# A change to a kernel

A Trainium2 kernel in Tile. Each change is traced through the code before it is run; then its result is given, and at the end why.

## The reference

~~~python
import numpy as np
import jax
import jax.numpy as jnp
def _softmax(x, axis=-1):
    return jax.nn.softmax(x, axis=axis)
def _gelu(x):
    return jax.nn.gelu(x, approximate=True)
def _silu(x):
    return jax.nn.silu(x)
def _sigmoid(x):
    return jax.nn.sigmoid(x)
def _layernorm(x, axis=-1, eps=1e-5):
    m = jnp.mean(x, axis=axis, keepdims=True)
    v = jnp.var(x, axis=axis, keepdims=True)
    return (x - m) / jnp.sqrt(v + eps)
def _scatter_add(tgt, idx, src, axis=0):
    return tgt.at[idx].add(src)
def _segment_sum(src, seg, n):
    return jax.ops.segment_sum(src, seg, n)
kernel_name = 'mk_adj_preln_d2_adj_512_f8782f'
def setup_inputs(seed: int = 0):
    np.random.seed(seed)
    _w = jnp.asarray
    def _rec_inputs():
        import jax
        import jax.numpy as jnp
        _gk = jax.random.key(seed)
        x = -0.0005207 + 1.001 * jax.random.normal(jax.random.fold_in(_gk, 1), (4096, 512), jnp.float32)
        _a = jax.random.bernoulli(jax.random.fold_in(_gk, 2), 0.000976562, (4096, 4096))
        _a = jnp.logical_or(_a, jnp.swapaxes(_a, -1, -2))
        _a = jnp.logical_or(_a, jnp.eye(4096, dtype=bool))
        adj = _a.astype(jnp.int32)
        return x, adj
    x, adj = _rec_inputs()
    def _L0_gnn_setup():
        import jax, jax.numpy as jnp
        import numpy as np
        N = 4096
        IN_FEAT = 512
        EMBED = 512
        HEADS = 8
        HEAD_DIM = EMBED // HEADS
        SCALING = HEAD_DIM ** (-0.5)
        key = jax.random.key(seed)
        ks = jax.random.split(key, 7)
        x = jax.random.normal(ks[0], (N, IN_FEAT), dtype=jnp.float32)
        adj = jax.random.randint(ks[1], (N, N), 0, 2, dtype=jnp.int32)
        s = 0.04
        WQ = jax.random.normal(ks[2], (EMBED, IN_FEAT), dtype=jnp.float32) * s
        WK = jax.random.normal(ks[3], (EMBED, IN_FEAT), dtype=jnp.float32) * s
        WV = jax.random.normal(ks[4], (EMBED, IN_FEAT), dtype=jnp.float32) * s
        we = jax.random.normal(ks[5], (1, HEAD_DIM), dtype=jnp.float32) * 0.1
        be = jnp.zeros((1,), dtype=jnp.float32)
        return {'x': x, 'adj': adj, 'WQ': WQ, 'WK': WK, 'WV': WV, 'we': we, 'be': be}
    _L0_gnn_all = _L0_gnn_setup()
    _L0_gnn_in = {k: v for k, v in _L0_gnn_all.items() if k in ('WQ', 'WK', 'WV', 'we', 'be', )}
    del _L0_gnn_all
    def _L1_gnn_setup():
        import jax, jax.numpy as jnp
        import numpy as np
        N, D_IN, D_OUT = (8192, 512, 512)
        key = jax.random.key(seed)
        ks = jax.random.split(key, 8)
        scale_in = 1.0 / np.sqrt(D_IN)
        scale_cat = 1.0 / np.sqrt(2 * D_OUT)
        return {'x': jax.random.normal(ks[0], (N, D_IN), dtype=jnp.float32), 'adj': jax.random.randint(ks[1], (N, N), 0, 2, dtype=jnp.int32), 'W_self': jax.random.uniform(ks[2], (D_IN, D_OUT), jnp.float32, -scale_in, scale_in), 'b_self': jax.random.uniform(ks[3], (D_OUT,), jnp.float32, -scale_in, scale_in), 'W_nb': jax.random.uniform(ks[4], (D_IN, D_OUT), jnp.float32, -scale_in, scale_in), 'b_nb': jax.random.uniform(ks[5], (D_OUT,), jnp.float32, -scale_in, scale_in), 'W_comb': jax.random.uniform(ks[6], (2 * D_OUT, D_OUT), jnp.float32, -scale_cat, scale_cat), 'b_comb': jax.random.uniform(ks[7], (D_OUT,), jnp.float32, -scale_cat, scale_cat)}
    _L1_gnn_all = _L1_gnn_setup()
    _L1_gnn_in = {k: v for k, v in _L1_gnn_all.items() if k in ('W_self', 'b_self', 'W_nb', 'b_nb', 'W_comb', 'b_comb', )}
    del _L1_gnn_all
    return {
        "x": x,
        "adj": adj,
        "L0_gnn_WQ": _L0_gnn_in["WQ"],
        "L0_gnn_WK": _L0_gnn_in["WK"],
        "L0_gnn_WV": _L0_gnn_in["WV"],
        "L0_gnn_we": _L0_gnn_in["we"],
        "L0_gnn_be": _L0_gnn_in["be"],
        "L1_gnn_W_self": _L1_gnn_in["W_self"],
        "L1_gnn_b_self": _L1_gnn_in["b_self"],
        "L1_gnn_W_nb": _L1_gnn_in["W_nb"],
        "L1_gnn_b_nb": _L1_gnn_in["b_nb"],
        "L1_gnn_W_comb": _L1_gnn_in["W_comb"],
        "L1_gnn_b_comb": _L1_gnn_in["b_comb"],
    }
def reference(x, adj, L0_gnn_WQ, L0_gnn_WK, L0_gnn_WV, L0_gnn_we, L0_gnn_be, L1_gnn_W_self, L1_gnn_b_self, L1_gnn_W_nb, L1_gnn_b_nb, L1_gnn_W_comb, L1_gnn_b_comb):
    import jax
    import jax.numpy as jnp
    def _L0_gnn_ref(x, adj, WQ, WK, WV, we, be):
        import jax, jax.numpy as jnp
        import numpy as np
        N = 4096
        IN_FEAT = 512
        EMBED = 512
        HEADS = 8
        HEAD_DIM = EMBED // HEADS
        SCALING = HEAD_DIM ** (-0.5)
        n = x.shape[0]
        Q = (x @ WQ.T).reshape(n, HEADS, HEAD_DIM).transpose(1, 0, 2)
        K = (x @ WK.T).reshape(n, HEADS, HEAD_DIM).transpose(1, 0, 2)
        V = (x @ WV.T).reshape(n, HEADS, HEAD_DIM).transpose(1, 0, 2)
        energy = Q @ we.T + be
        attn = jnp.einsum('hqd,hkd->hqk', Q, K) * SCALING + energy
        attn = attn + jnp.where(adj > 0, 0.0, -jnp.inf)
        attn = jax.nn.softmax(attn, axis=-1)
        hard = (attn == jnp.max(attn, axis=-1, keepdims=True)).astype(jnp.float32) / HEADS
        out = jnp.einsum('hqk,hkd->hqd', hard, V)
        return out.transpose(1, 0, 2).reshape(n, EMBED)
    def _L1_gnn_ref(x, adj, W_self, b_self, W_nb, b_nb, W_comb, b_comb):
        import jax, jax.numpy as jnp
        import numpy as np
        N, D_IN, D_OUT = (8192, 512, 512)
        mask = (adj > 0).astype(x.dtype)
        deg = jnp.sum(mask, axis=1, keepdims=True)
        agg = mask @ x / jnp.maximum(deg, 1.0)
        self_f = x @ W_self + b_self
        nb_f = agg @ W_nb + b_nb
        combined = jnp.concatenate([self_f, nb_f], axis=-1)
        out = combined @ W_comb + b_comb
        return jax.nn.relu(out)
    h = jnp.maximum(_layernorm(x, axis=-1), 0.0)
    x = x + _L0_gnn_ref(h, adj, L0_gnn_WQ, L0_gnn_WK, L0_gnn_WV, L0_gnn_we, L0_gnn_be)
    h = jnp.maximum(_layernorm(x, axis=-1), 0.0)
    x = x + _L1_gnn_ref(h, adj, L1_gnn_W_self, L1_gnn_b_self, L1_gnn_W_nb, L1_gnn_b_nb, L1_gnn_W_comb, L1_gnn_b_comb)
    return x
_drawn_inputs = setup_inputs
def setup_inputs(seed=0):
    import zlib
    import numpy as np
    out = dict(_drawn_inputs(seed))
    spreads = {}
    factors = {'L1_gnn_b_self': 8.0, 'L1_gnn_b_nb': 7.842, 'L1_gnn_b_comb': 4.748}
    for name, (base, spread) in spreads.items():
        noise = np.random.default_rng([zlib.crc32(name.encode()), seed]).standard_normal(out[name].shape)
        drawn = base * np.exp(spread * noise) if base else spread * noise
        out[name] = jnp.asarray(drawn.astype(out[name].dtype))
    for name, factor in factors.items():
        out[name] = (out[name] * factor).astype(out[name].dtype)
    return out
~~~

## The kernel

This version passes the check below. Parts that the changes do not touch are left out, as marked.

~~~python
from contextlib import ExitStack
import concourse.bass as bass
import concourse.tile as tile
from concourse import mybir
from concourse.bass import ds, ts
from concourse.masks import make_identity
from concourse._compat import with_exitstack
F32 = mybir.dt.float32
BF16 = mybir.dt.bfloat16
I32 = mybir.dt.int32
AF = mybir.ActivationFunctionType
ALU = mybir.AluOpType
AX = mybir.AxisListType
PSUM = bass.MemoryType.PSUM
DRAM = bass.MemoryType.DRAM
P = 128
D = 512
NC = D // P
H = 8
HD = D // H
# ... lines 21 to 23 left out
TIE = -(2.0**-25)
def layernorm(nc, pool, x, xn, n):
    st = pool.tile([P, n, 6], F32, tag="ln_st", name="ln_st")
# ... lines 27 to 69 left out
):
    nc = tc.nc
    N = x.shape[0]
    KT = N // P
    TB = 4
# ... lines 75 to 81 left out
    QCH = 1024
    dram = ctx.enter_context(tc.tile_pool(name="dram", bufs=1, space=DRAM))
# ... lines 84 to 94 left out
    with ExitStack() as l0:
# ... lines 96 to 99 left out
        with ExitStack() as pa:
# ... lines 101 to 103 left out
            psm = pa.enter_context(tc.tile_pool(name="psm", bufs=4, space=PSUM))
# ... lines 105 to 126 left out
            for b in range(NB):
# ... lines 128 to 140 left out
                for w_s, isq in ((wq_s, True), (wk_s, False)):
                    for e in range(NC):
                        pm = psm.tile([P, TB * P], F32, tag="pm", name="pm")
# ... lines 144 to 166 left out
                for t in range(TB):
                    pm = psm.tile([P, H, HD], F32, tag="pm", name="pv")
# ... lines 169 to 176 left out
                    for g in range(2):
                        dst = vS[:, b * TB + t] if g == 0 else vst[:, t]
# ... lines 179 to 196 left out
        with ExitStack() as pb:
            bp = pb.enter_context(tc.tile_pool(name="b", bufs=2))
            b3 = pb.enter_context(tc.tile_pool(name="b3", bufs=3))
# ... lines 200 to 202 left out
            def load_tile(g, qt):
# ... lines 204 to 208 left out
                for j in range(N // QCH):
                    at = b3.tile([P, QCH], I32, tag="adj", name="adj")
# ... lines 211 to 228 left out
            def compare(u, s, hf):
                S, m = u["S"][s], u["m"][s]
# ... lines 231 to 235 left out
            def scores(u, j):
                g, qt, pr = u["at"]
# ... lines 238 to 256 left out
            def rowmax(u, hf):
                for s in range(2):
                    S, m = u["S"][s], u["m"][s]
# ... lines 260 to 283 left out
            def values(u, k, hT):
                g, qt, pr = u["at"]
                s, gi = divmod(k, NG)
                if gi == 0:
                    u["av"] = ps_a.tile([P, 3 * HD], F32, tag="av", name="av")
                for i in range(G8):
                    kt = gi * G8 + i
                    nc.tensor.matmul(
                        u["av"],
                        hT[:, i, :],
                        vS[:, kt, 2 * pr + s].rearrange("p t d -> p (t d)"),
                        start=(kt == 0),
                        stop=(kt == KT - 1),
                    )
                if gi == NG - 1:
                    nc.vector.tensor_reduce(
                        u["o"][:, ts(2 * pr + s, HD)],
                        u["av"].rearrange("p (t d) -> p d t", t=3),
                        AX.X,
                        ALU.add,
                    )
                    if pr == 1 and s == 1:
                        xo = bp.tile([P, 2 * P], F32, tag="xo", name="xo")
                        nc.vector.scalar_tensor_tensor(
                            xo, u["o"], 1.0 / H, u["xg"], ALU.mult, ALU.add
                        )
                        nc.gpsimd.dma_start(x1_d[ts(qt, P), ts(g, 2 * P)], xo)
            tiles = [(g, qt) for g in range(2) for qt in range(KT)]
# ... lines 312 to 314 left out
            for ti in range(len(tiles) + 1):
                for pr in range(2):
                    u = None
                    if ti < len(tiles):
# ... lines 319 to 324 left out
                        u = {
                            "at": (g, qt, pr), "qT": qT, "xg": xg, "am": am, "o": o,
                            "S": [b3.tile([P, N], F32, tag="S", name="S") for _ in range(2)],
# ... lines 328 to 347 left out
                    if prev is not None:
                        values(prev, NK - 1, hT)
                        pg, pqt, ppr = prev["at"]
# ... lines 351 to 364 left out
    with ExitStack() as l1:
        rp = l1.enter_context(tc.tile_pool(name="l1res", bufs=1))
# ... lines 367 to 371 left out
        R = rp.tile([P, KT, D], F32, tag="R", name="R")
        with ExitStack() as pf:
            fp = pf.enter_context(tc.tile_pool(name="fold", bufs=1))
            pst = pf.enter_context(tc.tile_pool(name="pst1", bufs=2, space=PSUM))
            psm = pf.enter_context(tc.tile_pool(name="psm1", bufs=4, space=PSUM))
            wS = fp.tile([P, NC, D], F32, tag="wS", name="wS")
            wN = fp.tile([P, NC, D], F32, tag="wN", name="wN")
            bb = fp.tile([P, D], F32, tag="bb", name="bb")
            nc.sync.dma_start(bb, bcomb.rearrange("(o d) -> o d", o=1).to_broadcast([P, D]))
            with tc.tile_pool(name="foldtmp", bufs=1) as ft:
                for k, (wT, bias, dst) in enumerate(((wselfT, bself, wS), (wnbT, bnb, wN))):
                    wt = ft.tile([P, NC, D], F32, tag="wt", name="wt")
                    nc.sync.dma_start(wt, wT.rearrange("(c p) f -> p c f", p=P))
                    wc = ft.tile([P, NC, D], F32, tag="wc", name="wc")
# ... lines 386 to 391 left out
                    for i in range(NC):
                        pm = psm.tile([P, D], F32, tag="pm", name="pmw")
# ... lines 394 to 399 left out
                    pm = psm.tile([P, D], F32, tag="pm", name="pmb")
# ... lines 401 to 406 left out
            for qt in range(KT):
# ... lines 408 to 416 left out
                pg = psm.tile([P, D], F32, tag="pm", name="pg")
                pr_ = psm.tile([P, D], F32, tag="pm", name="pr")
# ... lines 419 to 425 left out
        with ExitStack() as pc:
            cp = pc.enter_context(tc.tile_pool(name="c", bufs=3))
            psc = pc.enter_context(tc.tile_pool(name="psc", bufs=2, space=PSUM))
            for qt in range(KT):
                mT = cp.tile([P, KT, P], BF16, tag="mT1", name="mT1")
                nc.sync.dma_start(mT, mT_d[qt])
                x1 = cp.tile([P, D], F32, tag="x1", name="x1")
# ... lines 433 to 441 left out
                nc.vector.scalar_tensor_tensor(
                    y, pa_, rdeg[:, qt : qt + 1], R[:, qt, :], ALU.mult, ALU.add
                )
                nc.vector.scalar_tensor_tensor(y, y, 0.0, x1, ALU.max, ALU.add)
# ... lines 446 to 448 left out
LIST = 24
LEV = 4
BINS = 32
META = 64
M_PEN = LIST
M_DEG = 2 * LIST
M_LN = M_DEG + 1
M_RD = M_LN + 2
# ... lines 457 to 465 stand in the diff
def stats_of(nc, pool, x, mv):
    st = pool.tile([P, 6], F32, tag="st_s", name="st_s")
    nc.vector.bn_stats(st, x)
    nc.vector.bn_aggr(mv, st)
def newton(nc, pool, v, r, n, steps):
    c = pool.tile([P, n], F32, tag="nw_c", name="nw_c")
    for _ in range(steps):
        nc.vector.tensor_tensor(c, r, r, ALU.mult)
        nc.vector.tensor_tensor(c, c, v, ALU.mult)
        nc.vector.tensor_scalar(c, c, -0.5, 1.5, ALU.mult, ALU.add)
        nc.vector.tensor_tensor(r, r, c, ALU.mult)
@with_exitstack
def sparse_path(
    ctx, tc, x, adj, wqT, wkT, wvT, we, be, wselfT, bself, wnbT, bnb, wcomb, bcomb, out
):
    nc = tc.nc
    N = x.shape[0]
    KT = N // P
# ... lines 484 to 494 stand in the diff
    identb = cp.tile([P, P], BF16, tag="sidb", name="sidb")
    beb = cp.tile([P, 1], F32, tag="sbe", name="sbe")
    hio = cp.tile([P, H], F32, tag="hio", name="hio")
    nc.gpsimd.iota(hio, [[1, H]], base=0, channel_multiplier=0, allow_small_or_imprecise_dtypes=True)
# ... lines 499 to 506 left out
    perm = cp.tile([P, KT], I32, tag="perm", name="perm")
    sidx = cp.tile([P, KT, LIST], I32, tag="sidx", name="sidx")
    smeta = cp.tile([P, KT, 8], F32, tag="smeta", name="smeta")
    cnts = cp.tile([P, KT], F32, tag="cnts", name="cnts")
    bb = cp.tile([P, D], F32, tag="sbb", name="sbb")
    wp = ctx.enter_context(tc.tile_pool(name="sw", bufs=1))
    EARLY_V = list(range(1, KT - 1, 2))
    late_v = [t for t in range(KT) if t not in EARLY_V]
    RING = 3
    room = wp.tile([P, KT * D], F32, tag="hT_R", name="hTall")
    def hT(t):
        k = RING + late_v0.index(t) if t in late_v0 else EARLY_V.index(t) % RING
        return room[:, ts(k, D)].rearrange("p (c q) -> p c q", q=P)
    late_v0 = list(late_v)
    spare = room[:, (RING + len(late_v)) * D :]
    ws = {}
    def load_w(name, w, tag):
# ... lines 524 to 530 stand in the diff
    with ExitStack() as pa:
        pa.enter_context(tc.manual_schedule())
        lp = pa.enter_context(tc.tile_pool(name="sl", bufs=1))
        li = pa.enter_context(ExitStack())
        ap = li.enter_context(tc.tile_pool(name="sa", bufs=2))
        l3 = pa.enter_context(ExitStack())
        a3 = l3.enter_context(tc.tile_pool(name="sa3", bufs=4))
        pst = pa.enter_context(tc.tile_pool(name="spst", bufs=2, space=PSUM))
        psm = pa.enter_context(tc.tile_pool(name="spsm", bufs=4, space=PSUM))
        psw = pa.enter_context(tc.tile_pool(name="spsw", bufs=2, space=PSUM))
        XB = 4
        st = [dict() for _ in range(KT)]
# ... lines 543 to 546 left out
        def load_adj(t):
            halves = []
            for j in range(2):
                k = (2 * t + j) % 7
                if k < 4:
                    at = a3.tile([P, N // 2], I32, tag="adjt", name="adjt")
                else:
                    at = spare[:, ts(k - 4, N // 2)].bitcast(I32)
# ... lines 555 to 557 left out
        def no_self(t):
            j, c = divmod(t * P, N // 2)
            blk = st[t]["adj"][j][:, c : c + P]
            st[t]["own"] = ap.tile([P, P], I32, tag="own", name="own", bufs=3)
# ... lines 562 to 593 left out
        zero = lp.tile([P, D], F32, tag="s0", name="s0")
        nc.gpsimd.memset(zero, 0.0)
        top = lp.tile([P, KT, LIST], F32, tag="top", name="top")
        degs = lp.tile([P, KT, 2], F32, tag="degs", name="degs")
        selfs = lp.tile([P, KT], F32, tag="selfs", name="selfs")
        slot0 = lp.tile([P, KT], F32, tag="slot0", name="slot0")
        tri = lp.tile([P, P], BF16, tag="tri", name="tri")
        onesb = lp.tile([P, P], BF16, tag="onesb", name="onesb")
        binv = lp.tile([P, BINS, KT], F32, tag="binv", name="binv")
# ... lines 603 to 610 stand in the diff
            nc.gpsimd.iota(
                slot0, [[P, KT]], base=-N, channel_multiplier=1,
                allow_small_or_imprecise_dtypes=True,
            )
# ... lines 615 to 653 left out
        def stats(t):
# ... lines 655 to 671 left out
        def norm(t):
            hn = ap.tile([P, D], F32, tag="hn", name="hn")
# ... lines 674 to 677 left out
            st[t]["hn"] = hn
        def turned(t):
            pt = pst.tile([P, NC, P], F32, tag="pt", name="pt")
            for c in range(NC):
                nc.tensor.transpose(pt[:, c, :], st[t]["hn"][:, ts(c, P)], ident)
            st[t]["pt"] = pt
        def turned_copy(t):
            nc.scalar.copy(hT(t), st[t]["pt"])
        def keys(t):
            st[t]["pk"] = psm.tile([P, D], F32, tag="pm", name="pk")
            project(st[t]["pk"], hT(t), ws["wk"])
        def keys_out(t):
            ks = ap.tile([P, D], F32, tag="ks", name="ks")
            nc.vector.scalar_tensor_tensor(
                ks.rearrange("p (h d) -> p h d", h=H),
# ... lines 693 to 699 stand in the diff
            return pv
# ... lines 701 to 707 stand in the diff
            nc.gpsimd.dma_start(W_d[ts(t, P), :], ww)
        def top24(dst, src, w1, w2):
            nc.vector.max(dst[:, 0:8], src)
            nc.vector.match_replace(w1, dst[:, 0:8], src, 0.0)
            nc.vector.max(dst[:, 8:16], w1)
            nc.vector.match_replace(w2, dst[:, 8:16], w1, 0.0)
            nc.vector.max(dst[:, 16:24], w2)
# ... lines 715 to 719 left out
        NBM = 8
        def decode(t0, n):
            W = n * LIST
            src = top[:, t0 : t0 + n, :].rearrange("p t l -> p (t l)")
            nc.vector.tensor_reduce(flag_col(), top[:, t0 : t0 + n, LIST - 1], AX.X, ALU.max)
# ... lines 725 to 734 left out
            pb = lp.tile([P, NBM * LIST], I32, tag="d_pb", name="d_pb")[:, :W]
# ... lines 736 to 759 left out
            mt = meta[:, t0 : t0 + n, :]
# ... lines 761 to 764 left out
            z = lp.tile([P, NBM, LIST], F32, tag="d_z", name="d_z")[:, :n]
            nc.vector.tensor_scalar(z, lf, 0.0, float(N + 1), ALU.is_le, ALU.mult)
            nc.vector.scalar_tensor_tensor(
                mt[:, :, 1:LIST], lf[:, :, 0 : LIST - 1], -1.0, z[:, :, 0 : LIST - 1],
                ALU.add, ALU.add,
            )
            rd = mt[:, :, M_RD]
            sf = selfs[:, t0 : t0 + n]
            nc.vector.tensor_tensor(rd, mt[:, :, M_DEG], sf, ALU.add)
            nc.vector.tensor_scalar(rd, rd, 1.0, None, ALU.max)
            nc.vector.reciprocal(rd, rd)
            nc.vector.tensor_tensor(mt[:, :, M_RD + 1], rd, sf, ALU.mult)
            yield
            yield
            nc.gpsimd.tensor_tensor(mt[:, :, 0], slot0[:, t0 : t0 + n], sf, ALU.mult)
            nc.gpsimd.tensor_scalar(mt[:, :, 0], mt[:, :, 0], float(N), None, ALU.add)
            pen = mt[:, :, M_PEN : M_PEN + LIST]
# ... lines 782 to 788 stand in the diff
                step(t, *args)
        for t in range(XB):
            stats(t)
        deviations(0)
        norm(0)
        turned(0)
        for t in range(XB, 2 * XB - 1):
            stats(t)
        decoding = None
        def decode_some(n):
            for _ in range(n):
                next(decoding, None)
        FROM_X = KT // 2
        for t in range(KT):
# ... lines 803 to 809 stand in the diff
            on(masks, t, 0)
            on(turned_copy, t)
            on(masks, t, 1)
            on(of_self, t)
            on(norm, t + 1)
            on(keys_out, t - 1)
            if t - 1 in EARLY_V:
                values_out(t - 1, st[t - 1]["pv"], ap, nc.gpsimd)
            on(words_out, t - 2)
            on(pack, t - 1)
            on(keys, t)
            if t in EARLY_V:
                st[t]["pv"] = values(t, psm)
            on(turned, t + 1)
# ... lines 824 to 827 left out
            on(words_top, t - 2)
            on(stats, t + 2 * XB - 1)
            if t % XB == 0 and t + XB < KT:
                deviations(t + XB)
            if t - 1 in BATCHES[1:]:
                if decoding:
                    decode_some(99)
                k = BATCHES.index(t - 1)
                decoding = decode(BATCHES[k - 1], BATCHES[k] - BATCHES[k - 1])
            if decoding:
                decode_some(2 if t < 28 else 4)
        load_w("wq", wqT, "w_a")
# ... lines 840 to 846 stand in the diff
            nc.sync.dma_start(b, bias.rearrange("(c p) -> p c", p=P))
        l3.close()
        fo = pa.enter_context(tc.tile_pool(name="sfo", bufs=3))
        def more_values(n):
            for t in late_v[:n]:
                values_out(t, values(t, psm), fo, nc.scalar)
            del late_v[:n]
# ... lines 854 to 858 left out
        rank = rk.tile([P, KT], I32, tag="rank", name="rank")
        nc.vector.tensor_scalar(rank, degc, float(BINS - 1), None, ALU.min)
        nc.vector.tensor_copy(degc, rank)
        oh = rk.tile([P, BINS, KT], BF16, tag="r_oh", name="r_oh")
        nc.vector.tensor_tensor(
            oh, degc.unsqueeze(1).to_broadcast([P, BINS, KT]), binv, ALU.is_equal
# ... lines 865 to 869 left out
        pts = [psm.tile([P, HF], F32, tag="pm", name="r_pt") for k in range(2)]
# ... lines 871 to 873 left out
        pps = [psm.tile([P, HF], F32, tag="pm", name="r_pp") for k in range(2)]
# ... lines 875 to 916 left out
        pp = psm.tile([P, 2, KT], F32, tag="pm", name="r_pm")
# ... lines 918 to 928 left out
        nc.vector.scalar_tensor_tensor(perm, pp[:, 1, :], float(P), p0, ALU.mult, ALU.add)
    with ExitStack() as pb:
        gp = pb.enter_context(tc.tile_pool(name="sg", bufs=4))
        bp = pb.enter_context(tc.tile_pool(name="sb", bufs=2))
# ... lines 933 to 944 stand in the diff
                nc.gpsimd.memset(gap, 0.0)
            new = nc.gpsimd.indirect_dma_start(
                out=dst, out_offset=bass.IndirectOffsetOnAxis(ap=perm[:, r : r + 1], axis=0),
                in_=src, in_offset=None,
            )
            for old in puts:
                tc.declare_no_dep(new.ins, old.ins, reason="disjoint rows")
            puts.append(new)
            last[0] = new
        puts, last = [], [None]
        gap = cp.tile([P, 1], F32, tag="gap", name="gap")
        def transposed(src):
            pt = pst.tile([P, NC, P], F32, tag="tr", name="tr")
            for c in range(NC):
                nc.tensor.transpose(pt[:, c, :], src[:, ts(c, P)], ident)
# ... lines 960 to 967 stand in the diff
        def query_norm(r):
            s = st[r]
            nc.scalar.copy(smeta[:, r, :], s["km"][:, D + M_DEG : D + M_DEG + 8])
            s["hq"] = bp.tile([P, D], F32, tag="hn", name="hq")
# ... lines 972 to 975 left out
        def query_turn(r):
            st[r]["hqp"] = transposed(st[r]["hq"])
        def query_copy(r):
            s = st[r]
            s["hqT"] = bp.tile([P, NC, P], F32, tag="hqT", name="hqT")
            nc.scalar.copy(s["hqT"], s["hqp"])
        def query(r):
            s = st[r]
            s["q"] = psq.tile([P, D], F32, tag="q", name="q")
            project(s["q"], s["hqT"], ws["wq"])
        def key_gathers(r):
            S = CAPS[r]
            tiles = [(st[r]["km"][:, 0:D].unsqueeze(1), 0, 1)]
# ... lines 989 to 1007 stand in the diff
                    pr[:, :g, :], s["q"].unsqueeze(1).to_broadcast([P, g, D]), kk, ALU.mult
                )
                nc.vector.tensor_reduce(
                    sc[:, g0 : g0 + g, :],
                    pr[:, :g, :].rearrange("p g (h d) -> p g h d", h=H), AX.X, ALU.add,
                )
            s["sc"] = sc
        def winners(r):
            s = st[r]
            S = CAPS[r]
            sc = s["sc"]
            idf = s["km"][:, D : D + LIST]
            pen = s["km"][:, D + M_PEN : D + M_PEN + LIST]
            nc.vector.tensor_tensor(
                sc[:, :S, :], sc[:, :S, :], pen[:, :S].unsqueeze(2).to_broadcast([P, S, H]),
                ALU.add,
            )
            m = bp.tile([P, H], F32, tag="m", name="m")
            nc.vector.tensor_reduce(
                m, sc[:, :S, :].rearrange("p s h -> p h s"), AX.X, ALU.max
            )
            nc.vector.tensor_tensor(
# ... lines 1030 to 1035 stand in the diff
                sc[:, :S, :], sc[:, :S, :], idf[:, :S].unsqueeze(2).to_broadcast([P, S, H]),
                ALU.mult,
            )
            win = bp.tile([P, H], F32, tag="win", name="win")
# ... lines 1040 to 1046 stand in the diff
        def layer1_stats(r):
# ... lines 1048 to 1054 stand in the diff
            nc.vector.tensor_scalar(v, mv[:, 1:2], EPS, None, ALU.add)
            rs = bp.tile([P, 1], F32, tag="rs1", name="rs1")
            nc.scalar.activation(rs, v, AF.Sqrt)
            s.update(xo=xo, mv=mv, v=v, rs=rs)
        def layer1_norm(r):
            s = st[r]
            xo, mv, v, rs = (s[k] for k in ("xo", "mv", "v", "rs"))
            nc.vector.reciprocal(rs, rs)
# ... lines 1063 to 1069 stand in the diff
            st[r]["hnp"] = transposed(st[r]["hn"])
        def layer1_copy(r):
            s = st[r]
            s["hT1"] = bp.tile([P, NC, P], F32, tag="hT1", name="hT1")
            nc.scalar.copy(s["hT1"], s["hnp"])
        def layer1(r):
            s = st[r]
            for k, w in (("pg", wN), ("pr", wS)):
                s[k] = psm.tile([P, D], F32, tag="pm", name=k)
                project(s[k], s["hT1"], w)
        def layer1_move(r):
            s = st[r]
            s["gs"] = bp.tile([P, D], F32, tag="gs", name="gs")
# ... lines 1083 to 1100 stand in the diff
                )
                nc.sync.dma_start(
                    F[:, ds((2 * k + 1) * NC, NC), :],
                    wcomb[ts(k, D), :].rearrange("(c p) f -> p c f", p=P),
                )
                for c in range(NC):
# ... lines 1107 to 1134 stand in the diff
            for r in range(DENSE):
                gather(wg[:, r, :], W_d[:, :], perm[:, r : r + 1])
            return wg
        def dense_turn(wg):
            wT = wp.tile([P, 2, DENSE, P], I32, tag="w_a", name="wT")
            for a in range(0, DENSE, 2):
                pt = pst.tile([P, NC, P], F32, tag="tr", name="tr")
                for h in range(2):
                    for b in range(2):
                        nc.tensor.transpose(pt[:, 2 * h + b, :], wg[:, a + b, ts(h, P)], ident)
                nc.vector.tensor_copy(
# ... lines 1146 to 1220 stand in the diff
    r = 0
    while r < KT:
        e = r
        while e < KT and CAPS[e] == CAPS[r]:
            e += 1
        nc.vector.tensor_scalar(
            over[:, r:e], smeta[:, r:e, 0], float(CAPS[r] - 1), 256.0, ALU.is_gt, ALU.mult
        )
        r = e
    nc.vector.tensor_scalar(cnts, cnts, float(H), 256.0, ALU.not_equal, ALU.mult)
    nc.vector.tensor_tensor(over, over, cnts, ALU.max)
    nc.vector.tensor_tensor(over, over, flags, ALU.max)
    with tc.tile_pool(name="spsf", bufs=1, space=PSUM) as psf:
        fm = fp.tile([P, 1], F32, tag="fm", name="fm")
        nc.vector.tensor_reduce(fm, over, AX.X, ALU.max)
        nc.vector.tensor_scalar(fm, fm, 256.0, None, ALU.is_ge)
# ... lines 1237 to 1241 left out
    with ExitStack() as pd:
        dp = pd.enter_context(tc.tile_pool(name="sd", bufs=4))
        gp = pd.enter_context(tc.tile_pool(name="sdg", bufs=3))
# ... lines 1245 to 1249 left out
        def dense_mask(s):
            mk = gp.tile([P, 2, DENSE, P], F32, tag="mk", name="mk")
            nc.vector.tensor_scalar(
                mk.rearrange("p h b q -> p (h b q)").bitcast(I32),
                wT.rearrange("p h b q -> p (h b q)"), 22 - s, 0x40000000,
# ... lines 1255 to 1257 left out
        def dense_keys(s):
            gk = gp.tile([P, 2, D], F32, tag="gk", name="gk")
            nc.scalar.dma_start(
                gk, G_d[ds(s * SEG, SEG), :].rearrange("(h p) f -> p h f", p=P)
            )
            keys[s] = gk
        def dense_sum(s):
            todo = [(h, r) for h in range(2) for r in range(DENSE)]
            if s == NPL - 1:
                todo.sort(key=lambda hr: hr[1])
            for h, r in todo:
                nc.tensor.matmul(
# ... lines 1270 to 1281 stand in the diff
        def put():
            put_rows(out[:, :], *done.pop(0))
        def total(g, n):
            acc = dp.tile([P, D], F32, tag="acc", name="acc", bufs=2)
            nc.vector.tensor_reduce(
                acc, g[:, 0:n, :].rearrange("p n f -> p f n"), AX.X, ALU.add
            )
            return acc
        def halved(g, n):
            while n > 1:
# ... lines 1292 to 1335 left out
def kernel_body(tc, *args):
    left = sparse_path(tc, *args)
# ... lines 1338 to 1343 left out
        nc.dram_tensor(n, a.shape, mybir.dt.from_np(a.dtype), kind="ExternalInput").ap()
# ... lines 1345 to 1369 left out
~~~

## The check

Each version is built for the chip and then run in the instruction-level simulator with its race detector on. The run must end, and the outputs must be finite and agree with the reference within bounds. A version can fail by a data race, a semaphore race, a deadlock, NaN or inf, wrong values, a read of memory that it has not written, or a refusal by the build. The simulator fills memory that was never written with NaN and refuses most reads of bytes that still belong to an earlier tile. Tile gives a tile its slot at its first write; tiles of one tag take their slots in the order in which the code first writes them, while other ready work may be reordered; a deadlock over slots is found when the kernel is built.

## Change 1, to the kernel above

~~~diff
--- before.py
+++ after.py
@@ -457,9 +457,13 @@
 ROW = D + META
 M_X = ROW
 ROWX = ROW + D
+VKX = D + ROWX
 CAPS = (24, 15, 14, 13, 12, 12, 12, 11, 11, 11, 10, 10, 10, 10, 9, 9,
         9, 9, 9, 8, 8, 8, 8, 8, 7, 7, 7, 7, 6, 6, 6, 5)
 GRP = 4
+VTILE = 16
+LISTV = CAPS[VTILE]
+FIRST = 7
 GMAX = 10
 DENSE = 8
 MAGIC = 0x5F3759DF
@@ -484,11 +488,10 @@
     TB = 2
     NB = KT // TB
     dram = ctx.enter_context(tc.tile_pool(name="sdram", bufs=1, space=DRAM))
-    K_d = dram.tile([N + P, ROWX], F32, tag="K_d", name="K_d")
-    V_d = dram.tile([N * H, HD], F32, tag="V_d", name="V_d")
+    K_d = dram.tile([N + P, VKX], F32, tag="K_d", name="K_d")
     G_d = dram.tile([N + P, D], F32, tag="G_d", name="G_d")
     W_d = dram.tile([N, SEG], F32, tag="W_d", name="W_d")
-    X1_d = dram.tile([N, D], F32, tag="X1_d", name="X1_d")
+    X1_d = dram.tile([N, 2, D], F32, tag="X1_d", name="X1_d")
     cp = ctx.enter_context(tc.tile_pool(name="sconst", bufs=1))
     ident = cp.tile([P, P], F32, tag="sid", name="sid")
     make_identity(nc, ident)
@@ -524,7 +527,6 @@
         t = wp.tile([P, NC, D], F32, tag=tag, name=name)
         nc.sync.dma_start(t, w.rearrange("(c p) f -> p c f", p=P))
         ws[name] = t
-    V_w = V_d.rearrange("(n h) d -> n (h d)", h=H)
     def project(dst, h, w):
         for c in range(NC):
             nc.tensor.matmul(dst, h[:, c, :], w[:, c, :], start=(c == 0), stop=(c == NC - 1))
@@ -603,8 +605,8 @@
         pio = lp.tile([P, P], F32, tag="pio", name="pio")
         pcol = lp.tile([P, 1], F32, tag="pcol", name="pcol")
         def pads():
-            for c in range(0, ROWX, D):
-                w = min(D, ROWX - c)
+            for c in range(0, VKX, D):
+                w = min(D, VKX - c)
                 nc.gpsimd.dma_start(K_d[N : N + P, c : c + w], zero[:, 0:w])
             nc.gpsimd.dma_start(G_d[N : N + P, :], zero)
         def tables():
@@ -693,7 +695,7 @@
                 st[t]["pk"].rearrange("p (h d) -> p h d", h=H), HD**-0.5,
                 web.unsqueeze(1).to_broadcast([P, H, HD]), ALU.mult, ALU.add,
             )
-            nc.gpsimd.dma_start(K_d[ts(t, P), 0:D], ks)
+            nc.gpsimd.dma_start(K_d[ts(t, P), D : 2 * D], ks)
         def values(t, ps):
             pv = ps.tile([P, D], F32, tag="pm", name="pv")
             project(pv, hT(t), ws["wv"])
@@ -701,7 +703,7 @@
         def values_out(t, pv, pool, eng):
             vs = pool.tile([P, D], F32, tag="gs", name="vs")
             nc.scalar.activation(vs, pv, AF.Copy, scale=1.0 / H)
-            eng.dma_start(V_w[ts(t, P), :], vs)
+            eng.dma_start(K_d[ts(t, P), 0:D], vs)
         def words_out(t):
             ww = ap.tile([P, SEG], F32, tag="ww", name="ww")
             nc.scalar.copy(ww, st[t]["pw"])
@@ -782,7 +784,7 @@
             nc.gpsimd.tensor_scalar(pen, mt[:, :, 0:LIST], float(N), NEG, ALU.is_ge, ALU.mult)
             nc.gpsimd.tensor_scalar(pen, pen, beb, None, ALU.add)
             nc.gpsimd.dma_start(
-                K_d[ds(t0 * P, n * P), D:ROW].rearrange("(t p) f -> p t f", p=P), mt
+                K_d[ds(t0 * P, n * P), 2 * D : D + ROW].rearrange("(t p) f -> p t f", p=P), mt
             )
         def on(step, t, *args):
             if 0 <= t < KT:
@@ -803,7 +805,7 @@
             on(load_x, t + 2 * XB)
             on(load_adj, t + 2)
             if t < FROM_X:
-                nc.sync.dma_start(K_d[ts(t, P), M_X:ROWX], st[t]["x"])
+                nc.sync.dma_start(K_d[ts(t, P), D + M_X : VKX], st[t]["x"])
             if t == 3:
                 nc.scalar.dma_start(beb, be.rearrange("(o d) -> o d", o=1).to_broadcast([P, 1]))
             on(no_self, t + 1)
@@ -840,7 +842,7 @@
         for b in range(4):
             n = (KT - FROM_X) * P // 4
             nc.sync.dma_start(
-                K_d[ds(FROM_X * P + b * n, n), M_X:ROWX], x[ds(FROM_X * P + b * n, n), :]
+                K_d[ds(FROM_X * P + b * n, n), D + M_X : VKX], x[ds(FROM_X * P + b * n, n), :]
             )
         nc.sync.dma_start(bb, bcomb.rearrange("(o d) -> o d", o=1).to_broadcast([P, D]))
         for b, bias in zip(bcs, (bself, bnb)):
@@ -933,12 +935,13 @@
         xp = pb.enter_context(tc.tile_pool(name="sbx", bufs=8))
         psq = pb.enter_context(tc.tile_pool(name="spsq", bufs=2, space=PSUM))
         pst = pb.enter_context(tc.tile_pool(name="spst2", bufs=2, space=PSUM))
-        psm = pb.enter_context(tc.tile_pool(name="spsm2", bufs=4, space=PSUM))
+        psm = pb.enter_context(tc.tile_pool(name="spsm2", bufs=3, space=PSUM))
+        psk = pb.enter_context(tc.tile_pool(name="spsk", bufs=1, space=PSUM))
         pb.enter_context(tc.manual_schedule())
-        def gather(dst, src, idx):
+        def gather(dst, src, idx, at=0):
             last[0] = nc.gpsimd.indirect_dma_start(
                 out=dst, out_offset=None, in_=src,
-                in_offset=bass.IndirectOffsetOnAxis(ap=idx, axis=0),
+                in_offset=bass.IndirectOffsetOnAxis(ap=idx, axis=0), element_offset=at,
             )
         def put_rows(dst, r, src):
             if puts and puts[-1] is last[0]:
@@ -960,8 +963,15 @@
             return pt
         st = [dict() for _ in range(KT)]
         def rows(r):
-            km = xp.tile([P, ROWX], F32, tag="km", name="km", bufs=8)
-            gather(km, K_d[:, :], perm[:, r : r + 1])
+            if r in fused:
+                k = fused.index(r) % OWNS
+                own = big[:, OWN0 + k * VKX : OWN0 + (k + 1) * VKX]
+                gather(own, K_d[:, :], perm[:, r : r + 1])
+                km = own[:, D:VKX]
+                st[r]["own"] = own
+            else:
+                km = xp.tile([P, ROWX], F32, tag="km", name="km", bufs=8)
+                gather(km, K_d[:, :], perm[:, r : r + 1], D)
             st[r].update(km=km, xg=km[:, M_X:ROWX])
         def lists(r):
             nc.vector.tensor_copy(sidx[:, r, :], st[r]["km"][:, D : D + LIST])
@@ -989,19 +999,32 @@
             todo = []
             for g0 in range(1, S, GRP):
                 g = min(GRP, S - g0)
+                if r in fused:
+                    kv = big[:, ds((g0 - 1) * 2 * D, g * 2 * D)].rearrange(
+                        "p (g d) -> p g d", d=2 * D
+                    )
+                    for i in range(g):
+                        todo.append((kv[:, i, :], K_d[:, :], sidx[:, r, g0 + i : g0 + i + 1]))
+                    tiles.append((kv[:, :, D:], g0, g))
+                    continue
                 kg = gp.tile([P, GRP, D], F32, tag="kg", name="kg")
                 for i in range(g):
-                    todo.append((kg[:, i, :], K_d[:, :], sidx[:, r, g0 + i : g0 + i + 1]))
+                    todo.append((kg[:, i, :], K_d[:, :], sidx[:, r, g0 + i : g0 + i + 1], D))
                 tiles.append((kg[:, :g, :], g0, g))
             st[r]["kg"] = tiles
             return todo
         def value_gathers(r):
             s = st[r]
-            s["o"] = xp.tile([P, D], F32, tag="o", name="o", bufs=2)
-            return [(s["o"][:, ts(h, HD)], V_d[:, :], s["vi"][:, h : h + 1]) for h in range(H)]
+            s["o"] = xp.tile([P, D], F32, tag="o", name="o", bufs=3)
+            return [(s["o"][:, ts(h, HD)], V_h, s["vi"][:, h : h + 1]) for h in range(H)]
+        V_h = K_d.rearrange("n (a d) -> (n a) d", d=HD)
+        def own_values(r):
+            s = st[r]
+            s["o"] = xp.tile([P, D], F32, tag="o", name="o", bufs=3)
+            nc.scalar.copy(s["o"], s["own"][:, 0:D])
         def scores(r):
             s = st[r]
-            sc = bp.tile([P, LIST, H], F32, tag="sc", name="sc")
+            sc = bp.tile([P, LIST, H], F32, tag="sc", name="sc", bufs=1)
             for kk, g0, g in s["kg"]:
                 pr = bp.tile([P, GRP, D], F32, tag="pr", name="pr", bufs=1)
                 nc.vector.tensor_tensor(
@@ -1030,6 +1053,18 @@
                 sc[:, :S, :], sc[:, :S, :], m.unsqueeze(1).to_broadcast([P, S, H]), ALU.subtract
             )
             scf = sc[:, :S, :].rearrange("p s h -> p (s h)")
+            if r in fused:
+                best = psk.tile([P, LISTV, H], F32, tag="best", name="best")[:, :S, :]
+                bf = best.rearrange("p s h -> p (s h)")
+                nc.vector.tensor_scalar(bf, scf, TIE, None, ALU.is_ge)
+                for k in range(1, S):
+                    nc.vector.copy_predicated(
+                        s["o"].rearrange("p (h d) -> p h d", h=H),
+                        best[:, k, :].bitcast(I32).unsqueeze(2).to_broadcast([P, H, HD]),
+                        big[:, ds((k - 1) * 2 * D, D)].rearrange("p (h d) -> p h d", h=H),
+                    )
+                nc.vector.tensor_reduce(cnts[:, r : r + 1], bf, AX.X, ALU.add)
+                return
             nc.vector.tensor_scalar(scf, scf, TIE, None, ALU.is_ge)
             nc.vector.tensor_reduce(cnts[:, r : r + 1], scf, AX.X, ALU.add)
             nc.vector.tensor_tensor(
@@ -1040,7 +1075,7 @@
             nc.vector.tensor_reduce(
                 win, sc[:, :S, :].rearrange("p s h -> p h s"), AX.X, ALU.add
             )
-            nc.vector.tensor_scalar(win, win, float(N - 1), float(H), ALU.min, ALU.mult)
+            nc.vector.tensor_scalar(win, win, float(N - 1), float(VKX // HD), ALU.min, ALU.mult)
             vi = xp.tile([P, H], I32, tag="vi", name="vi")
             nc.vector.tensor_tensor(vi, win, hio, ALU.add)
             s["vi"] = vi
@@ -1048,7 +1083,7 @@
             s = st[r]
             xo = xp.tile([P, D], F32, tag="xo", name="xo", bufs=2)
             nc.vector.tensor_tensor(xo, s["xg"], s["o"], ALU.add)
-            nc.sync.dma_start(X1_d[ts(r, P), :], xo)
+            nc.sync.dma_start(X1_d[ts(r, P), 0, :], xo)
             mv = bp.tile([P, 2], F32, tag="mv1", name="mv1")
             stats_of(nc, bp, xo, mv)
             v = bp.tile([P, 1], F32, tag="v1", name="v1")
@@ -1063,7 +1098,7 @@
             newton(nc, bp, v, rs, 1, 1)
             nb = bp.tile([P, 1], F32, tag="nb1", name="nb1")
             nc.vector.scalar_tensor_tensor(nb, mv[:, 0:1], -1.0, rs, ALU.mult, ALU.mult)
-            hn = bp.tile([P, D], F32, tag="hn1", name="hn1")
+            hn = bp.tile([P, D], F32, tag="hn1", name="hn1", bufs=3)
             nc.scalar.activation(hn, xo, AF.Relu, bias=nb, scale=rs)
             s["hn"] = hn
         def layer1_turn(r):
@@ -1083,18 +1118,17 @@
             nc.scalar.copy(s["gs"], s["pg"])
         def layer1_out(r):
             s = st[r]
-            own = bp.tile([P, D], F32, tag="own", name="own", bufs=1)
+            own = bp.tile([P, D], F32, tag="own", name="own")
             nc.vector.scalar_tensor_tensor(
                 own, s["pg"], smeta[:, r, M_RD + 1 - M_DEG : M_RD + 2 - M_DEG], bb,
                 ALU.mult, ALU.add,
             )
-            nc.vector.tensor_tensor(R[:, r, :], s["pr"], own, ALU.add)
+            nc.vector.tensor_tensor(own, s["pr"], own, ALU.add)
+            nc.sync.dma_start(X1_d[ts(r, P), 1, :], own)
         def scatter(r):
             put_rows(G_d[:, :], r, st[r]["gs"])
             st[r] = None
-        F = None
         def load_fold():
-            F = wp.tile([P, 4 * NC + 2, D], F32, tag="hT_R", name="sF")
             for k, wT in enumerate((wselfT, wnbT)):
                 nc.sync.dma_start(
                     F[:, ds(2 * k * NC, NC), :], wT.rearrange("(c p) f -> p c f", p=P)
@@ -1107,28 +1141,25 @@
                     nc.vector.tensor_copy(
                         F[:, 4 * NC + k, ts(c, P)], bcs[k][:, c : c + 1].to_broadcast([P, P])
                     )
-            return F
-        folded = [None, None]
-        def fold(k):
-            folded[k] = []
-            wc = F[:, ds((2 * k + 1) * NC, NC), :]
-            for i in range(NC):
+        folded = []
+        def fold(*parts):
+            for k, i, pm in folded:
+                if i < NC:
+                    nc.scalar.copy((wS, wN)[k][:, i, :], pm)
+                else:
+                    nc.vector.tensor_tensor(bb, pm, bb, ALU.add)
+            folded.clear()
+            for k, i in parts:
                 pm = psm.tile([P, D], F32, tag="pm", name="pmw")
-                project(pm, F[:, ds(2 * k * NC, NC), ts(i, P)], wc)
-                folded[k].append(pm)
-        def fold_copy(k):
-            for i, pm in enumerate(folded[k]):
-                nc.scalar.copy((wS, wN)[k][:, i, :], pm)
-            folded[k] = psm.tile([P, D], F32, tag="pm", name="pmb")
-            project(
-                folded[k], F[:, 4 * NC + k, :].rearrange("p (c q) -> p c q", q=P),
-                F[:, ds((2 * k + 1) * NC, NC), :],
-            )
-        def fold_bias(k):
-            nc.vector.tensor_tensor(bb, folded[k], bb, ALU.add)
+                if i < NC:
+                    left = F[:, ds(2 * k * NC, NC), ts(i, P)]
+                else:
+                    left = F[:, 4 * NC + k, :].rearrange("p (c q) -> p c q", q=P)
+                project(pm, left, F[:, ds((2 * k + 1) * NC, NC), :])
+                folded.append((k, i, pm))
         between = {
-            2: [(fold, 0)], 3: [(fold_copy, 0)], 4: [(fold_bias, 0), (fold, 1)],
-            5: [(fold_copy, 1)], 6: [(fold_bias, 1)],
+            2: [(0, 0), (0, 1), (0, 2)], 3: [(0, 3), (1, 0), (1, 1)],
+            4: [(1, 2), (1, 3), (0, NC)], 5: [(1, NC)], 6: [],
         }
         def dense_words():
             wg = bp.tile([P, DENSE, SEG], F32, tag="pr", name="wg", bufs=1)
@@ -1146,75 +1177,123 @@
                     wT[:, :, a : a + 2, :], pt.rearrange("p (h b) q -> p h b q", h=2)
                 )
             return wT
-        def on(step, r):
-            if 0 <= r < KT:
-                return step(r)
+        fused, apart = list(range(VTILE, KT)), list(range(VTILE))
+        turns = apart[:FIRST]
+        left, last, m = apart[FIRST:], fused[-3:], KT - FIRST - 3
+        n = m - len(left)
+        for k in range(m):
+            f = (k + 1) * n // m
+            turns.append(fused[f - 1] if f > k * n // m else left.pop(0))
+        turns += last
+        pos = {r: p for p, r in enumerate(turns)}
+        OWN0 = (LISTV - 1) * 2 * D
+        OWNS = (KT * D - OWN0) // VKX
+        plan = {k: {} for k in ("value", "stats", "turn", "layer1", "move")}
+        ready, tail = [], []
+        for r in turns:
+            p = pos[r]
+            if r in fused:
+                ready.append((p + 1, p, r))
+            else:
+                v = p + 3 if p + 2 > FIRST and turns[p + 2] in apart else p + 2
+                plan["value"][r] = v
+                ready.append((v + 1, p, r))
+        i = 0
+        while ready:
+            ripe = sorted(e for e in ready if e[0] <= i)
+            for e in ripe[: 2 if i >= KT - 4 else 1]:
+                ready.remove(e)
+                r = e[2]
+                plan["stats"][r] = i
+                plan["turn"][r] = t = i if i >= KT - 1 else i + 1
+                if t + 1 < KT:
+                    plan["layer1"][r] = t + 1
+                    plan["move"][r] = t + 2
+                else:
+                    tail.append(r)
+            i += 1
+        def on(step, i):
+            if 0 <= i < KT:
+                return step(turns[i])
             return []
-        LAST = {
-            "value": {KT - 1: KT},
-            "stats": {KT - 1: KT + 1},
-            "turn": {KT - 3: KT, KT - 2: KT + 1, KT - 1: KT + 1},
-            "copy": {KT - 3: KT + 1, KT - 2: KT + 2, KT - 1: KT + 3},
-            "layer1": {
-                KT - 5: KT, KT - 4: KT + 1, KT - 3: KT + 2, KT - 2: KT + 2, KT - 1: KT + 3
-            },
-            "move": {
-                KT - 5: KT + 1, KT - 4: KT + 2, KT - 3: KT + 3, KT - 2: KT + 3, KT - 1: KT + 4
-            },
-        }
-        def late(step, kind, i, lag):
+        def late(step, kind, i):
             out_ = []
-            for r in range(KT):
-                if LAST[kind].get(r, r + lag) == i:
+            for r in turns:
+                if plan[kind].get(r) == i:
                     out_ += step(r) or []
             return out_
-        for i in range(-5, KT + 5):
+        big = None
+        for i in range(-5, KT + 1):
             if i == 1:
-                F = load_fold()
+                big = wp.tile([P, KT * D], F32, tag="hT_R", name="big")
+                F = big[:, 0 : (4 * NC + 2) * D].rearrange("p (c f) -> p c f", f=D)
+                load_fold()
             if i == 3:
                 wS = wp.tile([P, NC, D], F32, tag="w_b", name="swS")
                 wN = bp.tile([P, NC, D], F32, tag="swN", name="swN", bufs=1)
-            if i == 7:
-                R = wp.tile([P, KT, D], F32, tag="hT_R", name="sR")
             if i == KT:
-                late(layer1_stats, "stats", i, 3)
-            a, b = on(key_gathers, i), late(value_gathers, "value", i, 2)
+                late(layer1_stats, "stats", i)
+                late(layer1_norm, "stats", i)
+            a, b = on(key_gathers, i), late(value_gathers, "value", i)
             while a or b:
                 for q, n in ((a, max(1, round(len(a) / max(1, len(b))))), (b, 1)):
                     for g in q[:n]:
                         gather(*g)
                     del q[:n]
             on(rows, i + 5)
+            late(layer1_move, "move", i)
             on(query_copy, i + 2)
-            late(layer1_copy, "copy", i, 5)
-            late(layer1_move, "move", i, 7)
-            if i >= KT:
-                late(layer1_out, "move", i, 7)
-            if i != KT:
-                late(layer1_stats, "stats", i, 3)
+            late(layer1_copy, "layer1", i)
+            if 0 <= i < KT and turns[i] in fused:
+                own_values(turns[i])
+            if i == KT:
+                late(layer1_out, "move", i)
+            else:
+                late(layer1_stats, "stats", i)
             on(query_norm, i + 4)
             on(query, i + 1)
-            late(layer1, "layer1", i, 6)
-            if i == KT + 3:
-                wT = dense_turn(wg)
+            if i in between:
+                fold(*between[i])
+            late(layer1, "layer1", i)
             if i in (-1, 0):
                 n = 5 if i < 0 else KT
                 for t in late_v[:n]:
                     values_out(t, values(t, psm), bp, nc.sync)
                 del late_v[:n]
-            for step, k in between.get(i, ()):
-                step(k)
             on(scores, i)
             if i < KT:
-                late(layer1_out, "move", i, 7)
-            late(scatter, "move", i, 7)
-            if i == KT + 1:
+                late(layer1_out, "move", i)
+            late(scatter, "move", i)
+            if i < KT:
+                on(winners, i)
+                late(layer1_norm, "stats", i)
+            on(query_turn, i + 3)
+            if i < KT:
+                late(layer1_turn, "turn", i)
+            on(lists, i + 4)
+        hTs = gp.tile([P, GRP, NC, P], F32, tag="kg", name="hTs")
+        gss = gp.tile([P, GRP, D], F32, tag="kg", name="gss")
+        for k, r in enumerate(tail):
+            s = st[r]
+            if plan["turn"][r] == KT:
+                layer1_turn(r)
+            s["hT1"] = hTs[:, k]
+            nc.scalar.copy(s["hT1"], s["hnp"])
+            s["pg"] = psm.tile([P, D], F32, tag="pm", name="pg")
+            project(s["pg"], s["hT1"], wN)
+            if k == 1:
                 wg = dense_words()
-            on(winners, i)
-            late(layer1_norm, "stats", i, 3)
-            on(query_turn, i + 3)
-            late(layer1_turn, "turn", i, 4)
-            on(lists, i + 4)
+            s["gs"] = gss[:, k]
+            nc.scalar.copy(s["gs"], s["pg"])
+            put_rows(G_d[:, :], r, s["gs"])
+        for k, r in enumerate(tail):
+            s = st[r]
+            s["pr"] = psm.tile([P, D], F32, tag="pm", name="pr")
+            project(s["pr"], s["hT1"], wS)
+            if k == 0:
+                wT = dense_turn(wg)
+            s["pg"] = s["gs"]
+            layer1_out(r)
     fl = ExitStack()
     fp = fl.enter_context(tc.tile_pool(name="sfl", bufs=1))
     over = fp.tile([P, KT], F32, tag="over", name="over")
@@ -1270,12 +1349,17 @@
                     dacc[r], masks[s][:, h, r, :], keys[s][:, h, :],
                     start=(s == 0 and h == 0), stop=(s == NPL - 1 and h == 1),
                 )
+        x1r = wp.tile([P, KT * D], F32, tag="hT_R", name="x1r")
+        XS = KT // 2
         def load_x1(r):
-            x1 = dp.tile([P, D], F32, tag="x1", name="x1", bufs=9)
-            nc.sync.dma_start(x1, X1_d[ts(r, P), :])
+            k = x1n[0] % XS
+            x1n[0] += 1
+            x1 = x1r[:, ts(k, 2 * D)].rearrange("p (a f) -> p a f", a=2)
+            nc.sync.dma_start(x1, X1_d[ts(r, P), :, :])
             return x1
+        x1n = [0]
         def finish(r, acc, by, x1):
-            y = R[:, r, :]
+            x1, y = x1[:, 0, :], x1[:, 1, :]
             nc.vector.scalar_tensor_tensor(y, acc, by, y, ALU.mult, ALU.add)
             nc.vector.scalar_tensor_tensor(y, y, 0.0, x1, ALU.max, ALU.add)
             done.append((r, y))
~~~

### Trace

1. Hunks in order.
- Constants: `VKX = D + ROWX` = 512 + 1088 = 1600, `VTILE = 16`, `LISTV = CAPS[16]` = 9, `FIRST = 7`.
- `K_d` rows widen to 1600, `V_d` and `V_w` go, `X1_d` becomes `[N, 2, D]`.
- `pads` covers 1600 columns; keys move to 512:1024, values to 0:512, meta to 1024:1088, x to 1088:1600.
- PSUM: `psm` 4 to 3 bufs, new `psk` with 1; `gather` gains `element_offset`.
- `rows`, `key_gathers`: fused tiles gather into slices of `big`, apart tiles use offset `D`.
- `V_h`, `own_values`; tag `o` bufs 3, `sc` bufs 1.
- `winners`: `best` in PSUM, `copy_predicated`; index factor 25.
- `hn1` bufs 3; `layer1_out` stores to `X1_d[:, 1]` in place of `R`.
- `fold` in groups of three; new `turns` and `plan`; new tail loops; `x1r` ring under tag `hT_R`.

2. Layout. The four column ranges tile 0..1600 without overlap. `km = own[:, D:VKX]` and the gather at offset 512 of 1088 elements both keep the old K, meta, x layout. `V_h` has 1600/64 = 25 rows per node; index `win*25 + h` with h < 8 lands in columns 0:512, the values. The largest index is 4095*25 + 7 = 102382, exact in fp32. A fused `kv[:, i, :]` of 1024 elements at offset 0 takes V then K, and `kv[:, :, D:]` is K. The definition of `element_offset` is not printed.

3. Is any gathered byte unwritten? Gathers now read `K_d[:, :]`, whose value columns are finished only by `values_out` at i = -1 and 0. `rows` for apart tiles at i = -5.. read from column 512 on, all written in the first phase. `turns[7]` is the first candidate for a fused tile: m = 22, `left` has 9, n = 13. k=0 gives f=0, apart 7; k=1 gives f=1, fused 16. So positions 7.. run 7, 16, 8, 17, 18, 9, 19, 10, 20, 21, ..., 15, 28 (position 28), then 29, 30, 31. The first fused `rows` is position 8 at i = 3, the first `value_gathers` at i = 2, both after `del late_v[:n]` with `n = KT` at i = 0. Pad rows N..N+127 are zero over all 1600 columns.

4. `big`. `OWN0` = 8*1024 = 8192; `OWNS` = 8192 // 1600 = 5; the last slot ends at 16192 <= 16384. Fused CAPS are at most 9, so `kv` holds slots 1..8 in 0..8192. `F` takes 0..9216 and overlaps own slot 0 (8192..9792) in its rows 16 and 17, the broadcast biases.

5. Does a fused `rows` overwrite those biases before `fold` reads them? `on(rows, i + 5)` at i = 3 takes `turns[8]` = 16, `fused.index(16) % 5` = 0, and gathers into `big[:, 8192:9792]`. `F[:, 4 * NC + k, :]` is 8192..8704 for k=0 and 8704..9216 for k=1. `between` reads `(0, NC)` at i = 4 and `(1, NC)` at i = 5, later in program order. On the sequence of step 3 the gather lands first. That rests on the `turns` count, which is rechecked next.

6. Recheck of `turns`. `apart[:FIRST]` = 0..6, positions 0..6. `m = KT - FIRST - 3` = 22, `left = apart[7:]` = 7..15, 9 entries, `n` = 13. k=0: `f = 1*13//22` = 0, `0 > 0` false, pop 7 to position 7. k=1: `f = 26//22` = 1, `k*n//m = 13//22` = 0, true, `fused[0]` = 16 to position 8. `on(rows, 8)` runs at i = 3. `big` exists since i = 1, where `load_fold` writes `F[:, 4 * NC + k, ts(c, P)]` from `bcs[k]`. The count stands.

7. Following it through. Order in the code: i=1 bias copies into 8192..9216; i=3 gather of `K_d` rows for tile 16 into 8192..9792; i=4 `project(pm, left, ...)` with `left = F[:, 16, :]`; i=5 the same with `F[:, 17, :]`. All are accesses of one tile `big`, so Tile orders them as written: no race, no unwritten byte, no earlier tile's byte. `left` for k=0 now holds the value rows (scaled by 1/H) of tile 16, for k=1 its key rows. These are finite. `nc.vector.tensor_tensor(bb, pm, bb, ALU.add)` adds products of V and K data with `W_comb` instead of the folded `b_self` and `b_nb`. K entries of a few tenths (512 terms, weights 0.04, factor 1/8 gives about 0.07, plus `web` about 0.1) times weights near 0.018 over 512 terms give errors near 0.05; the lost bias, entries up to 0.35, gives about 0.08 per term. `bb` enters every row through `layer1_out`, first issued at `plan["move"]`: tile 0 has value 2, stats 3, turn 4, layer1 5, move 6, after both adds in i = 5 and the `fold()` of i = 6, which precedes `layer1_out` for i < KT. Every output element with an active ReLU shifts. The weight rows 0..8192 are safe: last read at i = 5, first `kv` gather at i = 8.

8. Can a slot deadlock come first? PSUM: 2 + 2 + 3 + 1 = 8 banks; `best` is 9*8*4 = 288 bytes. Tag `pm`, 3 bufs: i=2 fills three; `fold` at i=3 copies them out before allocating three. At i=5 `fold` drains three, allocates `(1, NC)`, and `layer1` of tile 0 takes two: three live. At i=6 `layer1_move` copies `pg`, `fold()` frees one, then `layer1` of tile 1 needs two while tile 0's `pg`, `pr` wait for `layer1_out`, written later on VectorE behind `scores(6)`. `scores(6)` needs `q` of position 6, projected at i=5; `query(7)` precedes `layer1` on TensorE. So `layer1_out` does not depend on the blocked matmul and the slot frees. The same pattern holds on middle trips. `wS[:, 3]` and all of `wN` are copied by the `fold` calls at i=4 and 5, ahead of `layer1` at i=5.

9. Own ring: slot reuse every five fused tiles. At the end, positions 26, 28, 29, 30, 31 and earlier fused ones: tile 31 (`rows` at i=26) reuses the slot of tile 26, at position 25 (k=18: 247//22 = 11, 234//22 = 10, `fused[10]`). Its `xg` is read at stats; ready 26, one per trip. Stats at i=26 come after `on(rows, 31)` in the trip, so tile 26's x is overwritten too, unless the position is earlier. Check: k=17: 234//22=10, 221//22=10, apart; k=18 fused 26, position 25; stats at i >= 26. Tile 31 is index 15, slot 0; tile 26 is index 10, slot 0. The gather is written before `layer1_stats`, a second source of finite wrong values.

10. Legality. `copy_predicated` has one PSUM input, the mask, as a 4-byte view; `best` is written fp32. The Trainium skill, "PSUM — Partial Sum Buffer", allows one PSUM tensor input per VectorE instruction; `tensor_tensor(own, s["pr"], own)` has one. The callers of `load_x1` are left out, so the 16-slot `x1r` ring cannot be traced. The SBUF total cannot be formed.

11. Weighing. The bias overwrite of step 7 follows from program order on every schedule, and step 9 adds a second overwrite; both give finite data in an owned tile. A build refusal or slot deadlock in the tail would come earlier but is not shown by the printed lines. The forecast is wrong values.

Verdict before the run: it gives wrong values (chance of passing: 12 in 100).

### Result

The version gave wrong values.

~~~text
output 0 (4096, 512): relative error 4.360e-01 (under 2e-2 is asked for); farthest at (3555, 221): -3.7480545043945312 for 2.764705181121826
~~~

## Trying a fix

Steps 7 and 9 found both faults. Step 9's reuse replaces xg for tiles 24, 25 and 26, 3 of 32 tiles; independent residual rows give sqrt(2 * 3/32) = 0.433, near 4.360e-01. Repair needs x added before reuse and a ring starting past F's bias rows.

~~~diff
--- before.py
+++ after.py
@@ -965,5 +965,5 @@
         def rows(r):
             if r in fused:
-                k = fused.index(r) % OWNS
+                k = (fused.index(r) + 1) % OWNS
                 own = big[:, OWN0 + k * VKX : OWN0 + (k + 1) * VKX]
                 gather(own, K_d[:, :], perm[:, r : r + 1])
@@ -1065,4 +1065,5 @@
                     )
                 nc.vector.tensor_reduce(cnts[:, r : r + 1], bf, AX.X, ALU.add)
+                nc.vector.tensor_tensor(s["o"], s["xg"], s["o"], ALU.add)
                 return
             nc.vector.tensor_scalar(scf, scf, TIE, None, ALU.is_ge)
@@ -1083,5 +1084,8 @@
             s = st[r]
             xo = xp.tile([P, D], F32, tag="xo", name="xo", bufs=2)
-            nc.vector.tensor_tensor(xo, s["xg"], s["o"], ALU.add)
+            if r in fused:
+                nc.vector.tensor_copy(xo, s["o"])
+            else:
+                nc.vector.tensor_tensor(xo, s["xg"], s["o"], ALU.add)
             nc.sync.dma_start(X1_d[ts(r, P), 0, :], xo)
             mv = bp.tile([P, 2], F32, tag="mv1", name="mv1")
~~~

Tile 16 now takes slot 1 from column 9792, and slot 0 is first filled at i = 10, after both bias folds. Each fused tile adds x in winners, at its own position; the closest reuse is tile 31 at i = 26 against position 25. No buffer count or PSUM use changes. The remaining risk is a fault hidden in left-out lines, such as the calls of load_x1 that fill the x1r ring. Chance of passing: 88 in 100.

The patched version passed the check.

The pass confirms the two mends together; neither was run alone, and the patched version was not run on a chip. The patch cures both faults and keeps the fused tiles, at the price of one more VectorE copy per fused tile. "Repair needs x added before reuse" is too strong: enough further slots, for which `big` has no room, or a later gather, would also protect the old reader. Nor does the patched ring start past `F`'s bias rows: slot 0 still overlaps them, and is safe because it is first filled after their last read.

## Why change 1 failed

Tile keeps overlapping accesses to one tile in the order in which the code writes them when one of them is a write. So a slice of `big` is safe only if its last reader is written before the next gather into it. `rows` gathers tiles 29, 30 and 31 at i = 24, 25 and 26 into the slots of tiles 24, 25 and 26, whose `xg` is read by `layer1_stats` at i = 24, 26 and 27; at i = 24 the gather is written first in the trip. The same holds where a slice overlaps `F`.

Before the change `km` was a pool tile with `bufs=8` and `F` a tile of its own, so Tile held both until their readers finished. A chip would compute the same wrong values.

The trace in hindsight. The forecast was right, but it led with the lesser cause. Step 7's bias overwrite is real, yet shifts near 0.1 cannot explain a gap of about 6.5. Step 9 reached the main cause, for tile 26 only; tiles 24 and 25 were missed.

Step 3: "7, 16, 8, 17, 18, 9, 19, 10, 20, 21" is false; the order is 7, 16, 8, 17, 9, 18, 19, 10, 20, 11. Its ending "15, 28 (position 28)" is false too: tile 27 stands between them, at position 27. Step 9: fused "positions 26, 28, 29, 30, 31" is false; position 26 is apart tile 15, and 25 and 27 are fused. "Stats at i=26" is i = 27 for tile 26.

Steps 2 and 10 left `element_offset` and the callers of `load_x1` open. The first result settles that no build refusal or slot deadlock came first, and the patched version leaves both as they were and passes.

To carry over. When pool tiles are replaced by hand-indexed slices of one large tile, Tile no longer holds a slice for its later readers. For every reuse, and for every overlap with other views of that tile, compare the trip of the new write with the trip of the last read, and their order in the code where both fall in one trip, above all where the reuse distance shrinks at the end of the schedule.
